# A change to a kernel

A Trainium2 kernel in raw Bass. Each change is traced through the code before it is run; then its result is given, and at the end why.

## The inputs

From the reference program:

~~~python
kernel_name = 'mk_rec_standalone_d1_rec_r8_0dc4d7'
~~~

The reference program's inputs, by name, type and shape:

~~~text
r_x_idx: int32 [2048, 26]
L0_rec_embed_table: float32 [26, 12500, 16]
L0_rec_w1_table: float32 [26, 12500]
L0_rec_w1_bias: float32 [1]
L0_rec_mlp_w1: float32 [416, 400]
L0_rec_mlp_b1: float32 [400]
L0_rec_mlp_w2: float32 [400, 400]
L0_rec_mlp_b2: float32 [400]
L0_rec_mlp_w3: float32 [400, 1]
L0_rec_mlp_b3: float32 [1]
L0_rec_cin_w0: float32 [128, 26, 26]
L0_rec_cin_w1: float32 [128, 128, 26]
L0_rec_cin_w2: float32 [128, 128, 26]
L0_rec_lin_w: float32 [384, 1]
L0_rec_lin_b: float32 [1]
~~~

## The kernel

This version passes the check below. Parts that the changes do not touch are left out, as marked.

~~~python
from contextlib import ExitStack
import numpy as np
import concourse.bass as bass
from concourse import mybir
F32 = mybir.dt.float32
F32R = mybir.dt.float32r
F16 = mybir.dt.float16
I32 = mybir.dt.int32
ALU = mybir.AluOpType
ACT = mybir.ActivationFunctionType
AX = mybir.AxisListType
P = 128
BANK = 512
QUAD = BANK // P
GROUPS = (9, 9, 8)
LOOKS = 4
FIRST_LOOK = 2
LATER = 2
EARLY = 18
PER_UNIT = 2
COLS = 98
WIDE = 26
SHARES = 4
def look_tables():
    rows = np.arange(P)[:, None] + P * np.arange(SHARES)[None, :]
    return rows.astype(np.float32), np.broadcast_to(np.arange(WIDE, dtype=np.float32), (P, WIDE))
def pair_tables(f_all, one, low, lin_row):
    first = [sum(GROUPS[:g]) for g in range(3)]
    within = [(first[g] + i, first[g] + j) for g in range(3) for i in range(GROUPS[g]) for j in range(i, GROUPS[g])]
    cross = [(first[g] + i, first[h] + j) for g, h in ((0, 1), (0, 2), (1, 2))
             for i in range(GROUPS[g]) for j in range(GROUPS[h])]
    nw = len(within)
    place = {p: n for n, p in enumerate(within)}
    columns = within + [None, cross[-1]] + cross[:-1] + [(x,) for x in range(f_all)]
    pick = np.zeros((P, 2, len(columns)), np.float32)
    for e in range(2):
        for c, pair in enumerate(columns):
            if pair is None:
                pick[one, e, c] = 1.0
            else:
                for x in pair:
                    pick[f_all * e + x, e, c] = 1.0
                    pick[low + f_all * e + x, e, c] = 1.0
    to_sq = np.zeros((P, 3, P), np.float32)
    for g in range(3):
        for i in range(GROUPS[g]):
            for j in range(GROUPS[g]):
                a, b = sorted((first[g] + i, first[g] + j))
                row = i * GROUPS[g] + j
                if a == b:
                    to_sq[row, g, place[a, a]] = 1.0
                else:
                    to_sq[row, g, place[a, b]] = 0.5
                    to_sq[row, g, place[a, a]] = -0.5
                    to_sq[row, g, place[b, b]] = -0.5
    cross_sq = np.zeros((P, 2, P), np.float32)
    for n, (a, b) in enumerate(cross):
        for x in (a, b):
            cross_sq[n % P, n // P, place[x, x]] = -0.5
    cross_sq[(len(cross) - 1) % P, 1, P - 1] = 0.5
    put = np.zeros((P, lin_row + f_all), np.float32)
    for x in range(f_all):
        put[x, lin_row + x] = 1.0
    fm = np.zeros((P, 5), np.float32)
    for g in range(3):
        n = GROUPS[g]
        fm[0:n * n, g] = 0.5 * (1.0 - np.eye(n)).reshape(-1)
    fm[:, 3] = 1.0
    fm[0:len(cross) - P, 4] = 1.0
    flat = [np.eye(P, dtype=np.float32), to_sq, cross_sq, put, fm, *look_tables()]
    return pick.reshape(P, -1), np.concatenate([x.reshape(P, -1) for x in flat], axis=1)
def deepfm_cin_kernel(nc, x_idx, rows, w1_bias, mlp_w1, mlp_b1, mlp_w2, mlp_b2, mlp_w3, mlp_b3,
                      cin_w0, cin_w1, cin_w2, lin_w, lin_b, out):
    N, F = x_idx.shape
    R = rows.shape[1]
    D = R - 1
    V = rows.shape[0] // F
    K = cin_w0.shape[0]
    H = mlp_w1.shape[1]
    T = N // P
    HALF = F // 2
    N1, N2, N3 = GROUPS
    F2, F3 = N1, N1 + N2
    NW = sum(n * (n + 1) // 2 for n in GROUPS)
    ROW1 = NW
    NROW = NW + 1
    ORD = [N1 * N1, N2 * N2, N3 * N3]
    X12, X13, X23 = N1 * N2, N1 * N3, N2 * N3
    NX_ = X12 + X13 + X23
    WO = [0, ORD[0], ORD[0] + ORD[1]]
    XO = sum(ORD)
    LINO = XO + NX_
    NCOL = LINO + F
    NC = 3
    LIN = 96
    CK = [P, P, LIN + F]
    NQ = 4
    NU = NQ * NC
    NX = 2
    NPROD = NX + NU
    RING = 3
    C8 = D // 2
    XR = 2 * F
    ONE = XR
    LO = 64
    XK = LO + XR
    HR = H - 3 * P
    REST = LO + HR + 1
    HALF_P = P // 2
    LAST = V - COLS * (P - 1)
    YCOL = BANK - T
    assert COLS * P >= V > COLS * (P - 1) and WIDE * SHARES >= COLS and WIDE * R <= YCOL and K * F <= 2 * COLS * R
    assert K == P and XR < LO and NROW < P and NX_ - P - 1 == LIN and D == 16 and N % P == 0 and F == sum(GROUPS) and X12 <= P
    with ExitStack() as ctx:
        def sb(name, shape, dt=F32):
            return ctx.enter_context(nc.sbuf_tensor(name, shape, dt))
        def psum(name):
            return ctx.enter_context(nc.psum_tensor(name, [P, BANK], F32))
        def sem(name):
            return ctx.enter_context(nc.semaphore(name))
        BLOCKS = (("y12", 0, 0, WO[1], True, N2, N1, N2),
                  ("y12", 0, X12, XO + X12 + X13, True, N2, N1, N3),
                  ("y12", 1, X12 + X13, XO + X12, False, N1, N2, N3),
                  ("y13", 0, 0, WO[2], True, N3, N1, N3),
                  ("y13", 2, X13, XO, False, N1, N3, N2),
                  ("y23", 1, 0, WO[2], True, N3, N2, N3))
        pick_np, tables_np = pair_tables(F, ONE, LO, LIN)
        pick_dram = nc.inline_tensor(pick_np, name="pick_table").ap()
        tables_dram = nc.inline_tensor(tables_np, name="weight_tables").ap()
        idx_raw = sb("idx_raw", [P, T, F], I32)
        idx_wrap = sb("idx_wrap", [P, T, F])
        row_base = sb("row_base", [P, F], I32)
        row_ix = idx_raw
        EMB = 3
        emb = [sb(f"emb{t}", [P, F, R]) for t in range(EMB)]
        by_pos = sb("by_pos", [P, D, F])
        xt = [sb(f"xt{b}", [P, C8, P], F32R) for b in range(2)]
        x32 = [sb(f"x32_{b}", [XK, 4, P]) for b in range(2)]
        z_hi = sb("z_hi", [P, NC, BANK], F32R)
        z_lo = sb("z_lo", [P, NC, BANK], F32R)
        room_a = sb("room_a", [P, F * F + F * (F + 1)])
        left = room_a[:, 0:2 * BANK].rearrange("p (q n) -> p q n", q=2)
        folded = room_a[:, 2 * BANK:2 * BANK + P]
        sums = sb("sums", [P, 3 * BANK])
        acc = [sums[:, q * BANK:(q + 1) * BANK] for q in range(2)]
        prod_sum = sums[:, 2 * BANK:3 * BANK]
        pick = sb("pick", [P, 2, sum(CK)], F32R)
        tables = sb("tables", [P, tables_np.shape[1]])
        o = P
        ident = tables[:, 0:P]
        to_sq = tables[:, o:o + 3 * P].rearrange("p (g w) -> p g w", g=3)
        o += 3 * P
        cross_sq = tables[:, o:o + 2 * P].rearrange("p (c w) -> p c w", c=2)
        o += 2 * P
        put = tables[:, o:o + LIN + F]
        o += LIN + F
        fm = tables[:, o:o + 5]
        o += 5
        share_row = tables[:, o:o + SHARES]
        o += SHARES
        place = tables[:, o:o + WIDE]
        w0 = room_a[:, 0:F * F].rearrange("p (f g) -> p f g", g=F)
        LW = COLS * R
        w1_space = sb("w1_space", [P, 2 * LW])
        w1 = w1_space[:, 0:K * F].rearrange("p (k f) -> p k f", f=F)
        m1_space = sb("m1_space", [P, 2 * LW])
        m1_raw = m1_space[:, 0:C8 * H].rearrange("p (c h) -> p c h", h=H)
        look_raw = [space[:, LW * i:LW * (i + 1)] for space in (w1_space, m1_space) for i in range(2)]
        look_hi = [sb(f"look_hi{i}", [P, LW], F32R) for i in range(LOOKS)]
        look_lo = [sb(f"look_lo{i}", [P, LW], F32R) for i in range(LOOKS)]
        look_step1 = sb("look_step1", [P, T, LOOKS])
        look_step2 = sb("look_step2", [P, T, LOOKS])
        look_v = sb("look_v", [P, T, LOOKS])
        look_row = sb("look_row", [P, T, LOOKS])
        look_col = sb("look_col", [P, T, LOOKS])
        look_share = sb("look_share", [P, T, LOOKS])
        look_key = sb("look_key", [P, T, LOOKS])
        look_place = sb("look_place", [P, T, LOOKS])
        KEY_TILES = T - FIRST_LOOK - 1
        key_first = sb("key_first", [P, LOOKS, P], F16)
        key_row = w1_space[:, 0:KEY_TILES * LOOKS * P // 2].bitcast(F16).rearrange("p (t i n) -> p t i n", i=LOOKS, n=P)
        key_t = sb("key_t", [T * LOOKS, P], F16)
        one_hot = [sb(f"one_hot{b}", [P, SHARES, P], F32R) for b in range(2)]
        w2 = sb("w2", [P, K, F])
        lin = sb("lin", [P, 3])
        m_lin2 = sb("m_lin2", [P, F + 1])
        b_a = room_a[:, F * F:].rearrange("p (f g) -> p f g", g=F + 1)
        assert LINO + NCOL <= 3 * BANK
        ap_ = sums[:, 0:LINO]
        bp = sums[:, LINO:LINO + NCOL]
        y12 = m1_space[0:X12, 0:NX_]
        y13 = m1_space[0:X13, NX_:NX_ + X13 + X23]
        y23 = m1_space[0:X23, NX_ + X13 + X23:NX_ + X13 + 2 * X23]
        yl = m1_space[0:F, LW:LW + 2 * NX_]
        t_moved = sb("t_moved", [X12, 2, N3])
        t_own = sb("t_own", [X12, N3])
        t_part = sb("t_part", [X12, N3])
        t_pad = sb("t_pad", [X12, LIN + F])
        w2_space = w2[:].rearrange("p k f -> p (k f)")
        moved = w2_space[:, 0:3 * NCOL].rearrange("p (g c) -> p g c", g=3)
        total = w2_space[:, 3 * NCOL:6 * NCOL].rearrange("p (g c) -> p g c", g=3)
        by_row = sb("by_row", [P, 6, P])
        zw_hi = sb("zw_hi", [P, NC, P], F32R)
        zw_lo = sb("zw_lo", [P, NC, P], F32R)
        zt_hi = sb("zt_hi", [P, 2, LO + XR + LO], F32R)
        zt_lo = sb("zt_lo", [P, 2, LO + XR + LO], F32R)
        m1_hi = sb("m1_hi", [P, C8, H], F32R)
        m1_lo = sb("m1_lo", [P, C8 // 2, H], F32R)
        x_two = sb("x_two", [P, C8 // 2, P], F32R)
        m2_raw = w2_space[:, 0:4 * H].rearrange("p (c h) -> p c h", h=H)
        m2_hi = sb("m2_hi", [P, 3, H], F32R)
        m2_lo = sb("m2_lo", [P, 3, H], F32R)
        m2_rest = sb("m2_rest", [REST, H], F32R)
        w3_all = sb("w3_all", [P, H])
        h1 = sb("h1", [P, 3 * P + REST])
        h1t_hi = sb("h1t_hi", [P, 3, P], F32R)
        h1t_lo = sb("h1t_lo", [P, 3, P], F32R)
        h1t_rest = sb("h1t_rest", [REST, P], F32R)
        h2w3 = by_row[:].rearrange("p n w -> p (n w)")[:, 0:H]
        first_all = sb("first_all", [P, F])
        mlp_out = sb("mlp_out", [P, T])
        first = sb("first", [P, T])
        partial = sb("partial", [P, T])
        bias3 = sb("bias3", [P, 3])
        bias = sb("bias", [P, 1])
        y = sb("y", [P, T])
        ones = sb("ones", [P, 1])
        y_dram = [nc.dram_tensor(f"y{n}_scratch", (BLOCKS[n][5] * GROUPS[BLOCKS[n][1]] * BLOCKS[n][6] * BLOCKS[n][7],),
                                 F32).ap() for n in range(len(BLOCKS))]
        yl_dram = nc.dram_tensor("yl_scratch", (F, 2 * NX_), F32).ap()
        key_dram = nc.dram_tensor("key_scratch", (T * LOOKS, P), F16).ap()
        ps_s = [psum(f"ps_s{c}") for c in range(RING)]
        ps_t = psum("ps_t")
        ps_q = [psum("ps_q0"), psum("ps_q1")]
        ps_mlp = psum("ps_mlp")
        ps_y = psum("ps_y")
        idx0_in, idx_in, ix_step, ix_ready = sem("idx0_in"), sem("idx_in"), sem("ix_step"), sem("ix_ready")
        base_ready, tables_in, pick_in = sem("base_ready"), sem("tables_in"), sem("pick_in")
        m2_zeroed, m1_lo_zeroed = sem("m2_zeroed"), sem("m1_lo_zeroed")
        m1_zeroed, const_ready, moved_zeroed = sem("m1_zeroed"), sem("const_ready"), sem("moved_zeroed")
        w2_in, w1_in, w0_in = [sem(f"w2_in{h}") for h in range(2)], [sem(f"w1_in{h}") for h in range(2)], sem("w0_in")
        lin_in, m1_in, m2_in, small_in = sem("lin_in"), sem("m1_in"), sem("m2_in"), sem("small_in")
        m_done, m_copied, b_done, b_copied = sem("m_done"), sem("m_copied"), sem("b_done"), sem("b_copied")
        ap_ready, bp_ready = sem("ap_ready"), sem("bp_ready")
        t_copied = sem("t_copied")
        y_blocks, yl_block, s_blocks = sem("y_blocks"), sem("yl_block"), sem("s_blocks")
        y_copied, y_stored = sem("y_copied"), [sem(f"y_stored{n}") for n in range(7)]
        moved_in, t_in = [sem(f"moved_in{g}") for g in range(3)], sem("t_in")
        t_step, total_ready = sem("t_step"), sem("total_ready")
        by_row_done, by_row_copied = sem("by_row_done"), sem("by_row_copied")
        za_done, zlin_done = sem("za_done"), sem("zlin_done")
        zw_hi_ready, zw_lo_ready = sem("zw_hi_ready"), sem("zw_lo_ready")
        zt_hi_ready, zt_lo_ready = sem("zt_hi_ready"), sem("zt_lo_ready")
        m1_hi_ready, m2_hi_ready = sem("m1_hi_ready"), sem("m2_hi_ready")
        m1_lo_ready, m2_lo_ready, bias_ready = sem("m1_lo_ready"), sem("m2_lo_ready"), sem("bias_ready")
        look_zeroed, look_in, look_step = sem("look_zeroed"), [sem(f"look_in{i}") for i in range(LOOKS)], sem("look_step")
        look_hi_ready, look_lo_ready = sem("look_hi_ready"), sem("look_lo_ready")
        keys_out, keys_copied, keys_stored = sem("keys_out"), sem("keys_copied"), sem("keys_stored")
        keys_first_in, keys_in = sem("keys_first_in"), [sem(f"keys_in{b}") for b in range(2)]
        one_hot_ready, rows_out = sem("one_hot_ready"), sem("rows_out")
        look_masked, looked = sem("look_masked"), sem("looked")
        gathered = [sem(f"gathered{t}") for t in range(T)]
        gathered_late = sem("gathered_late")
        by_pos_ready = sem("by_pos_ready")
        filled = sem("filled")
        hi_ready = sem("hi_ready")
        lo_ready = sem("lo_ready")
        x_two_ready = sem("x_two_ready")
        x32_ready = sem("x32_ready")
        quad_done, q_bank_free = sem("quad_done"), sem("q_bank_free")
        third_done, prod_ready, y_done = sem("third_done"), sem("prod_ready"), sem("y_done")
        tri_prod, tri_added, prod_added, folds = sem("tri_prod"), sem("tri_added"), sem("prod_added"), sem("folds")
        h1_zeroed = sem("h1_zeroed")
        h1_done, h1_ready, h1t_done = sem("h1_done"), sem("h1_ready"), sem("h1t_done")
        h1t_hi_ready, h1t_lo_ready = sem("h1t_hi_ready"), sem("h1t_lo_ready")
        h2_done, mlp_done, row_sums = sem("h2_done"), sem("mlp_done"), sem("row_sums")
        partial_ready, y_ready, out_stored = sem("partial_ready"), sem("y_ready"), sem("out_stored")
        def by_row_ps(n):
            return (ps_mlp, ps_y)[n // 4][:, n % 4 * P:(n % 4 + 1) * P]
        def x_no(t, h):
            return NPROD * t + h
        def s_no(t, u):
            return NPROD * t + NX + u
        def looks(t):
            return LOOKS if FIRST_LOOK <= t < T else 0
        def look_no(t, i):
            return LOOKS * (t - FIRST_LOOK) + i
        def look_at(t, slot):
            n = LOOKS * t + slot - LATER
            return (FIRST_LOOK + n // LOOKS, n % LOOKS) if 0 <= n < look_no(T, 0) else None
        def looked_by(t):
            return min(max(LOOKS * t + 1 - LATER, 0), look_no(T, 0))
        LOOK_SPLIT = {3: 0, 5: 1, 7: 2, 9: 3}
        ROWS = {0: 0, 3: 1, 6: 2, 9: 3}
        KEYS = {4: 1, 6: 2, 9: 3}
        PICKED = {3: 0, 6: 1, 9: 2}
        CONSTS = 15
        WARM, WARM_FIRST, WARM_LAST = 8, 4, (4, 4)
        MOVES = [3 + 2, 2 + 2, 1 + 2]
        block = ctx.enter_context(nc.Block())
        def leave(eng, n):
            name, g, c0, col, ab, n_b, n_c, n_d = BLOCKS[n]
            n_a, here = GROUPS[g], {"y12": y12, "y13": y13, "y23": y23}[name]
            run = n_c * n_d
            order = [[run, n_a], [n_a * run, n_b]] if ab else [[run, n_b * n_a]]
            eng.dma_start(bass.AP(y_dram[n].tensor, y_dram[n].offset, order + [[1, run]]),
                          here[:, c0:c0 + run]).then_inc(y_stored[n], 16)
        def move(eng, n):
            name, g, c0, col, ab, n_b, n_c, n_d = BLOCKS[n]
            n_a = GROUPS[g]
            eng.wait_ge(y_stored[n], 16)
            eng.dma_start(moved[0:n_a * n_c, g, col:col + n_b * n_d].rearrange("p (b d) -> p b d", d=n_d),
                          bass.AP(y_dram[n].tensor, y_dram[n].offset,
                                  [[n_d, n_a * n_c], [n_a * n_c * n_d, n_b], [1, n_d]])).then_inc(moved_in[g], 16)
        def move_lin(eng, g, col, n, row, offset, st_a):
            n_a = GROUPS[g]
            eng.dma_start(moved[0:n_a * n_a, g, LINO + col:LINO + col + n],
                          bass.AP(yl_dram.tensor, yl_dram.offset + row * 2 * NX_ + offset,
                                  [[st_a, n_a], [2 * NX_, n_a], [1, n]])).then_inc(moved_in[g], 16)
        @block.sync
        def _(sp):
            by_tile = x_idx.rearrange("(p t) f -> p t f", t=T)
            sp.dma_start(idx_raw[:, 0:1, :], by_tile[:, 0:1, :]).then_inc(idx0_in, 16)
            sp.dma_start(idx_raw[:, 1:T, :], by_tile[:, 1:T, :]).then_inc(idx_in, 16)
            for h in range(2):
                ls = slice(HALF_P * h, HALF_P * (h + 1))
                sp.dma_start(w2[0:HALF_P, ls], cin_w2[0:HALF_P, ls]).then_inc(w2_in[h], 16)
            sp.wait_ge(w2_in[0], 16 * 2)
            for h in range(2):
                ls = slice(HALF_P * h, HALF_P * (h + 1))
                sp.dma_start(w1[0:HALF_P, ls], cin_w1[0:HALF_P, ls]).then_inc(w1_in[h], 16)
                if h == 0:
                    sp.wait_ge(m1_zeroed, 1)
                    sp.dma_start(m1_raw[0:XR, :, :], mlp_w1.rearrange("(c k) h -> k c h", k=XR)).then_inc(m1_in, 16)
                    sp.dma_start(m1_raw[ONE:ONE + 1, C8 - 2, :], mlp_b1.rearrange("(o h) -> o h", o=1)).then_inc(m1_in, 16)
            sp.dma_start(w0, cin_w0).then_inc(w0_in, 16)
            sp.dma_start(tables[:], tables_dram).then_inc(tables_in, 16)
            sp.dma_start(pick[:].rearrange("p e c -> p (e c)").bitcast(F32), pick_dram).then_inc(pick_in, 16)
            for n, copies in enumerate((1, 1, 1, 2, 2, 3)):
                sp.wait_ge(y_copied, copies)
                leave(sp, n)
            sp.wait_ge(moved_zeroed, 1)
            move(sp, 0)
            move(sp, 1)
            sp.wait_ge(y_stored[6], 16)
            move_lin(sp, 0, F2, N2, 0, 0, N2)
            move_lin(sp, 0, F3, N3, 0, X12, N3)
            move(sp, 2)
            move(sp, 4)
            W = 2 * NX_
            sp.dma_start(t_moved[:, 0, :], bass.AP(yl_dram.tensor, yl_dram.offset + F2 * W + X12,
                                                   [[N3, N1], [W, N2], [1, N3]])).then_inc(t_in, 16)
            sp.dma_start(t_moved[:, 1, :], bass.AP(yl_dram.tensor, yl_dram.offset + X12 + X13,
                                                   [[W, N1], [N3, N2], [1, N3]])).then_inc(t_in, 16)
            sp.wait_ge(keys_copied, 1)
            sp.dma_start(key_dram, key_t[:]).then_inc(keys_stored, 16)
            for g in range(3):
                sp.wait_ge(moved_in[g], 16 * MOVES[g])
            sp.wait_ge(keys_stored, 16)
            sp.dma_start(key_first[:].rearrange("p i n -> p (i n)"),
                         key_dram[LOOKS * FIRST_LOOK:LOOKS * (FIRST_LOOK + 1), :].rearrange(
                             "r n -> (r n)").partition_broadcast(P)).then_inc(keys_first_in, 16)
            sp.wait_ge(look_zeroed, 1)
            for i in range(LOOKS):
                if i == 2:
                    sp.wait_ge(m2_zeroed, 1)
                    sp.dma_start(m2_raw[:, 0:3, :], mlp_w2[0:3 * P, :].rearrange("(c k) h -> k c h", k=P)).then_inc(m2_in, 16)
                    for r in (0, 32, LO):
                        sp.dma_start(m2_raw[r:r + HR, 3, :], mlp_w2[3 * P:H, :]).then_inc(m2_in, 16)
                    for r in (32, LO):
                        sp.dma_start(m2_raw[r + HR:r + HR + 1, 3, :], mlp_b2.rearrange("(o h) -> o h", o=1)).then_inc(m2_in, 16)
                    sp.wait_ge(look_zeroed, 2)
                    for n in range(3, 6):
                        sp.wait_ge(y_stored[n], 16)
                at = (F - LOOKS + i) * V
                for r, r_end in ((0, 112), (112, P - 1)):
                    sp.dma_start(look_raw[i][r:r_end, :], rows[at + r * COLS:at + r_end * COLS, :].rearrange(
                        "(p c) r -> p (c r)", c=COLS)).then_inc(look_in[i], 16)
                sp.dma_start(look_raw[i][P - 1:P, 0:LAST * R], rows[at + (P - 1) * COLS:at + V, :].rearrange(
                    "(p c) r -> p (c r)", c=LAST)).then_inc(look_in[i], 16)
            sp.wait_ge(look_lo_ready, 2)
            o = FIRST_LOOK + 1
            for n, (a, b) in enumerate(((o, o + 2), (o + 2, T))):
                sp.dma_start(key_row[:, a - o:b - o].rearrange("p t i n -> p (t i n)"),
                             key_dram[LOOKS * a:LOOKS * b, :].rearrange("r n -> (r n)").partition_broadcast(P)
                             ).then_inc(keys_in[n], 16)
            sp.wait_ge(y_ready, 1)
            sp.dma_start(out.rearrange("(p t) o -> p (t o)", t=T), y[:]).then_inc(out_stored, 16)
            sp.wait_ge(out_stored, 16)
        @block.gpsimd
        def _(pool):
            pool.iota(row_base[:], pattern=[[V, F]], base=0, channel_multiplier=0).then_inc(base_ready, 1)
            SETUP_STEPS = {16: (m_done, 1), 22: (b_done, 1), 34: (s_blocks, 1), 41: (by_row_done, 1), 47: (za_done, 1)}
            for t in range(T):
                if t < 2:
                    pool.wait_ge(ix_ready, t + 1)
                if t >= EMB:
                    pool.wait_ge(by_pos_ready, 2 * (t - EMB + 1))
                    pool.wait_ge(row_sums, t - EMB + 1)
                for f in range(F - looks(t)):
                    if F * t + f in SETUP_STEPS:
                        signal, value = SETUP_STEPS[F * t + f]
                        pool.wait_ge(signal, value)
                    if t >= EMB - 1 and f and f % PER_UNIT == 0:
                        behind = s_no(t - EMB, NC + f // PER_UNIT - 1) if t >= EMB else s_no(0, f // PER_UNIT)
                        pool.wait_ge(hi_ready, behind + 1)
                    pool.indirect_dma_start(emb[t % EMB][:, f, :], None, rows,
                                            bass.IndirectOffsetOnAxis(row_ix[:, t, f:f + 1], 0)
                                            ).then_inc(gathered[t] if t < T - 1 or f < EARLY else gathered_late, 16)
        def within(mat, g, width):
            n, s = GROUPS[g], sum(GROUPS[:g])
            base = mat
            return bass.AP(base.tensor, base.offset + s * width + s, [list(base.ap)[0], [width, n], [1, n]])
        def across(mat, g, h, width, swapped=False):
            n, m = GROUPS[g], GROUPS[h]
            s, r = sum(GROUPS[:g]), sum(GROUPS[:h])
            off, st = (r * width + s, [[1, n], [width, m]]) if swapped else (s * width + r, [[width, n], [1, m]])
            return bass.AP(mat.tensor, mat.offset + off, [list(mat.ap)[0]] + st)
        ACROSS = ((0, 1, 0, X12), (0, 2, X12, X13), (1, 2, X12 + X13, X23))
        @block.scalar
        def _(act):
            for c in (2, 1, 0):
                act.dma_start(lin[:, c:c + 1], lin_w[c * K:(c + 1) * K, :]).then_inc(lin_in, 16)
            act.wait_ge(idx0_in, 16)
            for h in range(2):
                ls = slice(HALF_P * h, HALF_P * (h + 1))
                act.dma_start(w2[HALF_P:P, ls], cin_w2[HALF_P:P, ls]).then_inc(w2_in[h], 16)
            act.wait_ge(w2_in[0], 16 * 2)
            for h in range(2):
                ls = slice(HALF_P * h, HALF_P * (h + 1))
                act.dma_start(w1[HALF_P:P, ls], cin_w1[HALF_P:P, ls]).then_inc(w1_in[h], 16)
            act.wait_ge(lin_in, 16 * 3)
            act.activation(m_lin2[:, F:F + 1], lin[:, 1:2], ACT.Copy).then_inc(m_copied, 1)
            act.wait_ge(m_done, 1)
            act.activation(m_lin2[:, 0:F], ps_y[:, 0:F], ACT.Copy).then_inc(m_copied, 1)
            act.dma_start(w3_all[:], mlp_w3.rearrange("h o -> (o h)").partition_broadcast(P)).then_inc(small_in, 16)
            for c, v in enumerate((w1_bias, mlp_b3, lin_b)):
                act.dma_start(bias3[:, c:c + 1], v.partition_broadcast(P)).then_inc(small_in, 16)
            act.wait_ge(m1_in, 16 * 2)
            act.activation(m1_hi[0:LO], m1_raw[0:LO], ACT.Copy).then_inc(m1_hi_ready, 1)
            act.activation(m1_hi[LO:XK], m1_raw[0:XR], ACT.Copy).then_inc(m1_hi_ready, 1)
            act.wait_ge(w0_in, 16)
            for g in range(3):
                act.activation(ap_[:, WO[g]:WO[g] + ORD[g]].rearrange("p (i j) -> p i j", j=GROUPS[g]),
                               within(w0, g, F), ACT.Copy).then_inc(ap_ready, 1)
            def sum_first(t):
                act.activation(first_all[:], emb[t % EMB][:, :, D], ACT.Copy,
                               accum_out=first[:, t:t + 1]).then_inc(row_sums, 1)
            def copy_last_early():
                act.wait_ge(gathered[T - 1], 16 * EARLY)
                act.wait_ge(looked, look_no(T - 1, LOOKS))
                for fs in (slice(0, EARLY), slice(F - LOOKS, F)):
                    act.activation(by_pos[:, :, fs], emb[(T - 1) % EMB][:, fs, 0:D].rearrange("p f d -> p d f"), ACT.Copy)
            def copy_last_late():
                fs = slice(EARLY, F - LOOKS)
                act.wait_ge(gathered_late, 16 * (F - LOOKS - EARLY))
                act.activation(by_pos[:, :, fs], emb[(T - 1) % EMB][:, fs, 0:D].rearrange("p f d -> p d f"),
                               ACT.Copy).then_inc(by_pos_ready, 2)
            def copy_by_position(t):
                act.wait_ge(gathered[t], 16 * (F - looks(t)))
                if looks(t):
                    act.wait_ge(looked, look_no(t, LOOKS))
                act.activation(by_pos[:], emb[t % EMB][:, :, 0:D].rearrange("p f d -> p d f"),
                               ACT.Copy).then_inc(by_pos_ready, 2)
            def x_high(t, h):
                act.wait_ge(filled, x_no(t, h) + 1)
                ps = ps_s[x_no(t, h) % RING][0:XR, :].rearrange("p (c n) -> p c n", c=4)
                act.activation(xt[t % 2][0:XR, 4 * h:4 * h + 4, :], ps, ACT.Copy).then_inc(hi_ready, 1)
            def x_pairs(t):
                act.activation(x_two[0:XR], xt[t % 2][0:XR, 0:C8:2, :].bitcast(F32), ACT.Copy)
                act.activation(x_two[LO:XK], xt[t % 2][0:XR, 1:C8:2, :].bitcast(F32), ACT.Copy).then_inc(x_two_ready, 1)
            def x_full(t, h):
                act.wait_ge(lo_ready, x_no(t, h) + 1)
                act.activation(x32[t % 2][LO * h:LO * h + XR],
                               ps_s[x_no(t, h) % RING][0:XR, :].rearrange("p (c n) -> p c n", c=4),
                               ACT.Copy).then_inc(x32_ready, 1)
            def square(t, u):
                q, c = divmod(u, NC)
                ps, k = ps_s[s_no(t, u) % RING], (P, P, LIN)[c]
                act.wait_ge(filled, s_no(t, u) + 1)
                act.activation(z_hi[0:k, c, :], ps[0:k, :], ACT.Square)
                if c == 2:
                    act.activation(z_hi[LIN:LIN + F, c, :], ps[LIN:LIN + F, :], ACT.Copy)
                if c == 0 and not (t == T - 1 and u == 0):
                    if NQ * t + q >= 2:
                        act.wait_ge(prod_ready, NQ * t + q - 1)
                    act.activation(left[0:k, q % 2, :], ps[0:k, :], ACT.Square)
                act.activation(ps[0:k, :], ps[0:k, :], ACT.Square).then_inc(hi_ready, 1)
            def hidden1(t):
                act.wait_ge(h1_done, t + 1)
                if t == 0:
                    act.wait_ge(const_ready, CONSTS)
                act.activation(h1[:, 0:H], ps_mlp[:, 0:H], ACT.Relu)
                act.activation(h1[:, 3 * P + 32:3 * P + 96 - 32 + HR].rearrange("p (a b) -> p a b", b=HR)[:, 0:3:2, :],
                               ps_mlp[:, 3 * P:H].unsqueeze(1).to_broadcast([P, 2, HR]),
                               ACT.Relu).then_inc(h1_ready, 1)
            def hidden1_high(t):
                act.wait_ge(h1t_done, t + 1)
                act.activation(h1t_rest[:], ps_mlp[0:REST, 3 * P:BANK], ACT.Copy)
                act.activation(h1t_hi[:], ps_mlp[:, 0:3 * P].rearrange("p (c n) -> p c n", c=3),
                               ACT.Copy).then_inc(h1t_hi_ready, 1)
            def look_high(i):
                act.wait_ge(look_in[i], 48)
                act.activation(look_hi[i][:], look_raw[i][:], ACT.Copy).then_inc(look_hi_ready, 1)
            def second_high():
                act.wait_ge(m2_in, 16 * 6)
                act.activation(m2_hi[:], m2_raw[:, 0:3, :], ACT.Copy).then_inc(m2_hi_ready, 1)
                act.activation(m2_rest[:], m2_raw[0:REST, 3, :], ACT.Copy).then_inc(m2_hi_ready, 1)
            def tile(t):
                for u in range(NC, NU):
                    if u == NU - 2 and t + 1 < T - 1:
                        copy_by_position(t + 1)
                    square(t, u)
                    if u == NU - 1 and t + 1 == T - 1:
                        copy_last_early()
                        copy_last_late()
                    if t == 0 and u in LOOK_SPLIT:
                        look_high(LOOK_SPLIT[u])
                    if t == 0 and u == 8:
                        second_high()
                    if u == 5:
                        hidden1(t)
                    if u == 7:
                        hidden1_high(t)
            def start_tile(t):
                x_high(t, 0)
                x_high(t, 1)
                x_full(t, 0)
                square(t, 0)
                x_full(t, 1)
                square(t, 1)
                square(t, 2)
                x_pairs(t)
                sum_first(t)
            act.wait_ge(b_done, 1)
            for h in range(2):
                act.activation(b_a[:, HALF * h:HALF * (h + 1), :],
                               ps_q[h][:, 0:HALF * (F + 1)].rearrange("p (f g) -> p f g", g=F + 1),
                               ACT.Copy).then_inc(b_copied, 1)
            act.wait_ge(b_copied, 2)
            for g in range(3):
                act.activation(bp[:, WO[g]:WO[g] + ORD[g]].rearrange("p (i j) -> p i j", j=GROUPS[g]),
                               within(b_a, g, F + 1), ACT.Copy).then_inc(bp_ready, 1)
            act.activation(bp[:, LINO:NCOL], b_a[:, :, F], ACT.Copy).then_inc(bp_ready, 1)
            act.wait_ge(y_blocks, 1)
            act.activation(y12, ps_mlp[0:X12, 0:NX_], ACT.Copy).then_inc(y_copied, 1)
            act.wait_ge(y_blocks, 2)
            act.activation(y13, ps_y[0:X13, 0:X13 + X23], ACT.Copy).then_inc(y_copied, 1)
            act.activation(y23, ps_y[0:X23, X13 + X23:X13 + 2 * X23], ACT.Copy).then_inc(y_copied, 1)
            act.wait_ge(yl_block, 1)
            act.activation(yl, ps_s[2][0:F, 0:2 * NX_], ACT.Copy).then_inc(y_copied, 1)
            act.wait_ge(y_copied, 4)
            act.dma_start(yl_dram, yl).then_inc(y_stored[6], 16)
            act.activation(t_own[:], ps_y[0:X12, BANK - N3:BANK], ACT.Copy).then_inc(t_copied, 1)
            act.wait_ge(keys_out, 1)
            act.activation(key_t[:], ps_s[0][0:T * LOOKS, 0:P], ACT.Copy).then_inc(keys_copied, 1)
            copy_by_position(0)
            act.wait_ge(moved_zeroed, 1)
            move(act, 3)
            move(act, 5)
            act.wait_ge(y_stored[6], 16)
            move_lin(act, 1, 0, N1, F2, NX_, N1)
            move_lin(act, 1, F3, N3, F2, X12 + X13, N3)
            move_lin(act, 2, 0, N1, F3, NX_ + X12, N1)
            move_lin(act, 2, F2, N2, F3, NX_ + X12 + X13, N2)
            x_high(0, 0)
            x_high(0, 1)
            x_full(0, 0)
            x_full(0, 1)
            act.wait_ge(by_row_done, 1)
            for n, k in enumerate(ORD + [F, P, NX_ - P]):
                w = NW if n == 3 else NROW
                act.activation(by_row[0:k, n, 0:w], by_row_ps(n)[0:k, 0:w], ACT.Copy).then_inc(by_row_copied, 1)
            for c, k in ((1, P), (2, LIN)):
                act.activation(zw_hi[0:k, c, 0:NROW], by_row_ps(c + 3)[0:k, 0:NROW], ACT.Copy,
                               scale=0.5).then_inc(zw_hi_ready, 1)
            act.wait_ge(t_step, 2)
            act.wait_ge(const_ready, CONSTS)
            for e in range(2):
                c = LO + F * e + F3
                act.activation(zt_hi[0:X12, e, c:c + N3], t_pad[:, LIN + F3:LIN + F], ACT.Copy,
                               scale=0.5).then_inc(zt_hi_ready, 1)
            act.wait_ge(zlin_done, 1)
            act.activation(zw_hi[LIN:LIN + F, 2, 0:NW], ps_q[0][LIN:LIN + F, 0:NW], ACT.Copy).then_inc(zw_hi_ready, 1)
            square(0, 0)
            square(0, 1)
            act.wait_ge(za_done, 1)
# ... lines 588 to 596 left out
        def _(dve):
            dve.wait_ge(base_ready, 1)
            for n, ts in enumerate((slice(0, 1), slice(1, T))):
                dve.wait_ge(idx_in if n else idx0_in, 16)
                dve.tensor_scalar(idx_wrap[:, ts], idx_raw[:, ts], 0.0, float(V), ALU.is_lt,
                                  ALU.mult).then_inc(ix_step, 1)
# ... lines 603 to 609 left out
            MAGIC = 12582912.0
# ... lines 611 to 668 left out
            def x_low(t, h):
                dve.wait_ge(hi_ready, x_no(t, h) + 1)
                dve.tensor_tensor(xt[t % 2][LO:XK, 4 * h:4 * h + 4, :],
                                  ps_s[x_no(t, h) % RING][0:XR, :].rearrange("p (c n) -> p c n", c=4),
                                  xt[t % 2][0:XR, 4 * h:4 * h + 4, :].bitcast(F32),
                                  ALU.subtract).then_inc(lo_ready, 1)
            def z_low(t, u):
                k = CK[u % NC]
                dve.wait_ge(hi_ready, s_no(t, u) + 1)
                ps = ps_s[s_no(t, u) % RING][0:k, :]
                z = dve.tensor_tensor(z_lo[0:k, u % NC, :], ps, z_hi[0:k, u % NC, :].bitcast(F32), ALU.subtract)
                if t == T - 1 and u == 0:
                    dve.wait_ge(prod_ready, NQ * t - 1)
                    dve.tensor_scalar(left[0:k, 0, :], ps, 1.0, None, ALU.mult).then_inc(lo_ready, 1)
                else:
                    z.then_inc(lo_ready, 1)
            def times_left(t, q):
                dve.wait_ge(quad_done, NQ * t + q + 1)
                ps = ps_q[q % 2][0:NROW, :]
                dve.tensor_tensor(ps if q else acc[0][0:NROW, :], ps, left[0:NROW, q % 2, :],
                                  ALU.mult).then_inc(prod_ready, 1)
                if q == 0:
                    dve.nop().then_inc(q_bank_free, 1)
            def sum_of(q):
                return acc[q % 2] if q < NQ - 1 else prod_sum
            def add_product(t, q):
                dve.wait_ge(prod_ready, NQ * t + q + 1)
                if q == 3:
                    dve.wait_ge(tri_added, t + 1)
                    dve.wait_ge(q_bank_free, NQ * t + q)
                    if t:
                        dve.wait_ge(folds, t)
                dve.tensor_tensor(sum_of(q)[0:NROW, :], ps_q[q % 2][0:NROW, :], acc[(q - 1) % 2][0:NROW, :],
                                  ALU.add).then_inc(q_bank_free, 1)
            def times_third(t):
                dve.wait_ge(third_done, t + 1)
                dve.tensor_tensor(ps_t[0:XK, :], ps_t[0:XK, :], x32[t % 2][:].rearrange("p c n -> p (c n)"),
                                  ALU.mult).then_inc(tri_prod, 1)
            def add_third(t):
                s = acc[(NQ - 2) % 2][0:XK, :]
                dve.wait_ge(tri_prod, t + 1)
                dve.wait_ge(q_bank_free, NQ * t + NQ - 1)
                dve.tensor_tensor(s, ps_t[0:XK, :], s, ALU.add).then_inc(tri_added, 1)
            def fold(t):
                dve.wait_ge(q_bank_free, NQ * t + NQ)
                if t:
                    dve.wait_ge(y_done, t)
                dve.tensor_reduce(folded[0:NROW, :], prod_sum[0:NROW, :].rearrange("p (j n) -> p n j", j=QUAD), AX.X,
                                  ALU.add).then_inc(folds, 1)
            def hidden1_low(t):
                dve.wait_ge(h1t_hi_ready, t + 1)
                dve.tensor_tensor(h1t_rest[0:HR], ps_mlp[0:HR, 3 * P:BANK], h1t_rest[0:HR].bitcast(F32),
                                  ALU.subtract)
                dve.tensor_tensor(h1t_lo[:], ps_mlp[:, 0:3 * P].rearrange("p (c n) -> p c n", c=3),
                                  h1t_hi[:].bitcast(F32), ALU.subtract).then_inc(h1t_lo_ready, 1)
            def hidden2(t):
                dve.wait_ge(h2_done, t + 1)
                dve.scalar_tensor_tensor(h2w3, ps_mlp[:, 0:H], 0.0, w3_all[:], ALU.max, ALU.mult,
                                         accum_out=mlp_out[:, t:t + 1]).then_inc(mlp_done, 1)
# ... lines 728 to 775 left out
            def second_low():
                dve.wait_ge(m2_hi_ready, 2)
                dve.tensor_tensor(m2_lo[:], m2_raw[:, 0:3, :], m2_hi[:].bitcast(F32), ALU.subtract).then_inc(m2_lo_ready, 1)
                dve.tensor_tensor(m2_rest[32:32 + HR + 1], m2_raw[32:32 + HR + 1, 3, :],
                                  m2_rest[32:32 + HR + 1].bitcast(F32), ALU.subtract).then_inc(m2_lo_ready, 1)
            def look_low(i):
                dve.wait_ge(look_hi_ready, i + 1)
                dve.tensor_tensor(look_lo[i][:], look_raw[i][:], look_hi[i][:].bitcast(F32),
                                  ALU.subtract).then_inc(look_lo_ready, 1)
            def keys_to_one_hot(t, i):
                if i == 0 and t == FIRST_LOOK:
                    dve.wait_ge(keys_first_in, 16)
                elif i == 0 and t in (FIRST_LOOK + 1, FIRST_LOOK + 3):
                    dve.wait_ge(keys_in[(t - FIRST_LOOK) // 2], 16)
                n = look_no(t, i)
                keys = key_first[:, i:i + 1, :] if t == FIRST_LOOK else key_row[:, t - FIRST_LOOK - 1, i:i + 1, :]
                if n >= 2:
                    dve.wait_ge(rows_out, n - 1)
                dve.tensor_tensor(one_hot[n % 2][:], keys.to_broadcast([P, SHARES, P]),
                                  share_row.unsqueeze(2).to_broadcast([P, SHARES, P]),
                                  ALU.is_equal).then_inc(one_hot_ready, 1)
# ... lines 797 to 851 left out
            for t in range(T):
                tile(t)
                if t + 1 < T - 1:
                    start_tile(t + 1)
                elif t + 1 < T:
                    start_last()
            dve.wait_ge(third_done, T)
# ... lines 859 to 875 left out
        def _(pe):
# ... lines 877 to 895 left out
            def swapped(mat, c, n, m):
                return mat[:, c:c + n * m].rearrange("p (a b) -> p b a", b=m)
            pe.matmul(ps_mlp[0:X12, 0:NX_], ap_[:, X1:X2], bp[:, X1:XE], start=True, stop=False)
            pe.matmul(ps_mlp[0:X12, X12:NX_], bp[:, X1:X2], ap_[:, X2:XE], start=False, stop=True).then_inc(y_blocks, 1)
# ... lines 900 to 919 left out
            def ring_bank(k):
                if k >= RING:
                    pe.wait_ge(lo_ready, k - RING + 1)
                return ps_s[k % RING]
            def x_half(t, h):
                ps = ring_bank(x_no(t, h))
                pe.wait_ge(by_pos_ready, 2 * t + h + 1)
                for c in range(4):
                    d = 2 * (4 * h + c)
                    mm = pe.transpose(ps[0:XR, c * P:(c + 1) * P],
                                      by_pos[:, d:d + 2, :].rearrange("p d f -> p (d f)"), ident)
                mm.then_inc(filled, 1)
            def picked(t, u):
                q, c = divmod(u, NC)
                h, e = divmod(q, 2)
                ps = ring_bank(s_no(t, u))
                if u in (1, 2):
                    pe.wait_ge(x32_ready, 2 * t + u)
                if c == 0:
                    pe.wait_ge(lo_ready, x_no(t, h) + 1)
                pe.matmul(ps[0:CK[c], :], pick[:, e, c * P:c * P + CK[c]], xt[t % 2][:, 4 * h:4 * h + 4, :],
                          start=True, stop=True).then_inc(filled, 1)
# ... lines 942 to 966 left out
            def sum_products(t):
                if looked_by(t + 1):
                    pe.wait_ge(looked, looked_by(t + 1))
                pe.wait_ge(folds, t + 1)
                pe.matmul(ps_y[:, YCOL + t:YCOL + t + 1], folded[0:NROW, :], ones[0:NROW, :],
                          start=True, stop=True).then_inc(y_done, 1)
            def sum_last():
                t = T - 1
                pe.wait_ge(looked, look_no(T - 1, LOOKS))
                parts = ((acc[(NQ - 2) % 2], NROW, q_bank_free, NQ * T - 1), (acc[1], XK, tri_added, T),
                         (prod_sum, NROW, prod_ready, NQ * T))
                for n, (mat, k, signal, value) in enumerate(parts):
                    pe.wait_ge(signal, value)
                    for j in range(QUAD):
                        mm = pe.matmul(ps_y[:, YCOL + t:YCOL + t + 1], mat[0:k, j * P:(j + 1) * P], ones[0:k, :],
                                       start=(n == 0 and j == 0), stop=(n == 2 and j == QUAD - 1))
                mm.then_inc(y_done, 1)
            def keep_warm(ps, times):
                for n in range(times):
                    pe.matmul(ps[:, 0:H], m1_hi[0:XK, 0, 0:P], m1_hi[0:XK, 1, :], start=True, stop=True)
            def hidden1_whole(t):
                if t:
                    pe.wait_ge(mlp_done, t)
                x = xt[t % 2]
                pe.wait_ge(lo_ready, x_no(t, 1) + 1)
                for c in range(C8):
                    pe.matmul(ps_mlp[:, 0:H], x[0:XK, c, :], m1_hi[0:XK, c, :], start=(c == 0), stop=False)
            def hidden1(t):
                if t == 0:
                    pe.wait_ge(m1_lo_ready, 2)
                if t < T - 1:
                    hidden1_whole(t)
                pe.wait_ge(x_two_ready, t + 1)
                for c in range(C8 // 2):
                    mm = pe.matmul(ps_mlp[:, 0:H], x_two[0:XK, c, :], m1_lo[0:XK, c, :], start=False,
                                   stop=(c == C8 // 2 - 1))
                mm.then_inc(h1_done, 1)
            def hidden1_transposed(t):
                pe.wait_ge(h1_ready, t + 1)
                for c, k in ((0, P), (1, P), (2, P), (3, REST)):
                    mm = pe.transpose(ps_mlp[0:k, c * P:(c + 1) * P], h1[:, c * P:c * P + k], ident)
                mm.then_inc(h1t_done, 1)
            def hidden2(t):
                if t == 0:
                    pe.wait_ge(m2_hi_ready, 2)
                    pe.wait_ge(m2_lo_ready, 2)
                pe.wait_ge(h1t_lo_ready, t + 1)
                for c in range(3):
                    pe.matmul(ps_mlp[:, 0:H], h1t_lo[:, c, :], m2_hi[:, c, :], start=(c == 0), stop=False)
                    pe.matmul(ps_mlp[:, 0:H], h1t_hi[:, c, :], m2_lo[:, c, :], start=False, stop=False)
                    pe.matmul(ps_mlp[:, 0:H], h1t_hi[:, c, :], m2_hi[:, c, :], start=False, stop=False)
                mm = pe.matmul(ps_mlp[:, 0:H], h1t_rest[:], m2_rest[:], start=False, stop=True)
                mm.then_inc(h2_done, 1)
# ... lines 1020 to 1038 left out
            for n, col, k in blocks:
                if n != 3:
                    o, j = by_row_ps(n)[0:k, ROW1:NROW], n if n < 3 else n - 1
                    pe.matmul(o, ap_[:, col:col + k], lin[:, 0:1], start=(n % 4 == 0), stop=False)
                    pe.matmul(o, ident[0:k, 0:k], fm[0:k, j:j + 1], start=False, stop=False)
# ... lines 1044 to 1068 left out
            for t in range(T):
                after = t + 1 if t + 1 < T else None
                for u in range(NU):
                    more = after is not None and after < T - 1
# ... lines 1073 to 1091 left out
                if after is None:
                    sum_last()
                elif after < T - 1:
                    hidden2(t)
                    picked(after, 1)
                    picked(after, 2)
                else:
                    hidden2(t)
                    free = ring_bank(s_no(after, 0))
# ... lines 1101 to 1108 left out
def kernel(**inputs):
# ... lines 1110 to 1123 left out
    args = [nc.dram_tensor(k, a.shape, mybir.dt.from_np(a.dtype), kind="ExternalInput").ap() for k, a in arrays.items()]
    out = nc.dram_tensor("out", (arrays["x_idx"].shape[0], 1), F32, kind="ExternalOutput").ap()
    deepfm_cin_kernel(nc, *args, out)
    return run_bass_kernel_spmd(nc, [arrays], core_ids=[0]).results[0]["out"]
~~~

## The check

Each version is built for the chip and then run in the instruction-level simulator with its race detector on. The run must end, and the outputs must be finite and agree with the reference within bounds. A version can fail by a data race, a semaphore race, a deadlock, NaN or inf, wrong values, a read of memory that it has not written, or a refusal by the build. The simulator fills memory that was never written with NaN and refuses most reads of bytes that still belong to an earlier tile.

## Change 1, to the kernel above

~~~diff
--- before.py
+++ after.py
@@ -18,6 +18,7 @@
 LATER = 2
 EARLY = 18
 PER_UNIT = 2
+IN_FLIGHT = 2
 COLS = 98
 WIDE = 26
 SHARES = 4
@@ -404,6 +405,14 @@
                     if t >= EMB - 1 and f and f % PER_UNIT == 0:
                         behind = s_no(t - EMB, NC + f // PER_UNIT - 1) if t >= EMB else s_no(0, f // PER_UNIT)
                         pool.wait_ge(hi_ready, behind + 1)
+                    if F * t + f >= IN_FLIGHT + 16:
+                        landed = f - IN_FLIGHT + 1
+                        if landed <= 0:
+                            pool.wait_ge(gathered[t - 1], 16 * (F - looks(t - 1) + landed))
+                        elif t < T - 1 or landed <= EARLY:
+                            pool.wait_ge(gathered[t], 16 * landed)
+                        else:
+                            pool.wait_ge(gathered_late, 16 * (landed - EARLY))
                     pool.indirect_dma_start(emb[t % EMB][:, f, :], None, rows,
                                             bass.IndirectOffsetOnAxis(row_ix[:, t, f:f + 1], 0)
                                             ).then_inc(gathered[t] if t < T - 1 or f < EARLY else gathered_late, 16)
~~~

### Trace

1. Hunks.
   - Hunk 1 adds the integer `IN_FLIGHT = 2`, with no buffer.
   - Hunk 2 adds, in the `gpsimd` gather loop and before each `indirect_dma_start`, one wait on `gathered[t - 1]`, `gathered[t]` or `gathered_late`, once `F * t + f >= 18`. It adds no memory access, bank, shape or operand.

2. Values in use. `GROUPS = (9, 9, 8)` and the assert `F == sum(GROUPS)` give F = 26. `looks(t)` is 0 for t below 2 and 4 from t = 2 on, so tiles 0 and 1 issue 26 gathers and later tiles issue 22. Each gather increments by 16.

3. Can a wait name more than was issued?
   - t=0, f=18: `landed` is 17, so the wait is `gathered[0] >= 272`. Gathers 0..17 are issued, worth 288.
   - t=1, f=0: `landed` is -1, so the wait is `gathered[0] >= 16 * 25 = 400` of 416. At f=1 it is 416 of 416.
   - t=1, f=2: `landed` is 1, so `gathered[1] >= 16` with two gathers issued.
   - t=3, f=0: `F - looks(2) - 1` is 21, so 336 of 352.
   - Last tile: f=19 gives `landed` 18, so `gathered[T - 1] >= 288`, the whole of `EARLY`. f=20 gives `gathered_late >= 16` with f=18 and f=19 issued. f=21 gives 32 with three issued.

   Every wait is for gathers already issued.

4. Deadlock? A gather's completion needs no later instruction, and the new waits sit on `pool` behind the gathers they count. They delay the `hi_ready`, `by_pos_ready` and `row_sums` cycle without adding an edge to an unissued instruction. The maxima in step 3 close this.

5. Memory? The destination `emb[t % EMB][:, f, :]` and the offsets `row_ix[:, t, f:f + 1]` are unchanged. The reuse waits `pool.wait_ge(by_pos_ready, 2 * (t - EMB + 1))` and `row_sums` still precede each reused tile. No wait was removed, so no new unordered access or unwritten read arises.

6. Which increments can satisfy a new wait? Take t=0, f=18. The 18 gathers 0..17 all carry `.then_inc(gathered[t] ..., 16)` on `gathered[0]`, and the line asks for 17 of them: `pool.wait_ge(gathered[t], 16 * landed)`. Does anything make gather 17 land after gather 16? The earlier pool waits before f=18 on this tile (`ix_ready`, `m_done` at 16) do not wait on any gather. From 0 to 17, nothing has waited on `gathered[0]` at all, so all 18 may be in flight.

7. Does the one pool queue order them? The Trainium skill, on DMA, says that two DMAs through one engine start in order but may complete their writes otherwise, and that nothing orders the 16 engines. It also says that with two DMAs sharing a semaphore, a threshold for the earlier can be reached by the later one's engine increments; it advises one semaphore per in-flight slot. So 272 of 288 can be met by gathers 0..16, or by a mix containing some of 17's sixteen increments. That is a wait different increments can meet.

8. Middle trip: t=1, f=10 waits `gathered[1] >= 144` with ten gathers issued, 160. The wait at f=9 asked for 128, leaving gather 8 and gather 9 possibly in flight; either may supply the count. The same ambiguity recurs on nearly every trip. Only exact totals escape: f=1 of a tile (416 of 416 for tile 0), and `gathered[T - 1] >= 288` once `gathered_late` takes over.

9. Do the printed waits already do this? `act.wait_ge(gathered[t], 16 * (F - looks(t)))` takes the full total. `copy_last_early` takes 288, with later gathers moved to `gathered_late`. `look_in[i]` is 48 for three DMAs, `m2_in` is `16 * 6` for six, and `moved_in` uses the totals in `MOVES`. `w2_in`, `w1_in`, `keys_in` and `y_stored` are split. Partial DMA counts on a semaphore with another increment outstanding appear first in the added lines.

10. Does harmlessness excuse it? The new wait only throttles, and no data is read on its strength; numbers would stay right. The fault is in the wait itself, which the race detector judges apart from values. The skill does not say how the detector treats several gathers of one pool queue, so some doubt remains.

11. Weighing. Deadlock, memory and legality close in steps 3 to 5. The fault met first should be the wait `gathered[0] >= 272` at t=0, f=18, present on every schedule since no line orders the 18 gathers' increments. The forecast is a semaphore race. A pass would require the detector to take one queue's gathers as completing in order.

Verdict before the run: it fails with a semaphore race (chance of passing: 17 in 100).

### Result

The version failed with a semaphore race.

~~~text
SemaphoreRace: Pool (I-189) waits for semaphore $176 gathered0 >= 272, which can be met by Pool (I-134) (incremented it to 16), Pool (I-137) (incremented it to 32), Pool (I-140) (incremented it to 48), Pool (I-143) (incremented it to 64), Pool (I-146) (incremented it to 80), Pool (I-149) (incremented it to 96), Pool (I-152) (incremented it to 112), Pool (I-155) (incremented it to 128), Pool (I-158) (incremented it to 144), Pool (I-161) (incremented it to 160), Pool (I-164) (incremented it to 176), Pool (I-167) (incremented it to 192), Pool (I-170) (incremented it to 208), Pool (I-173) (incremented it to 224), Pool (I-176) (incremented it to 240), Pool (I-179) (incremented it to 256), Pool (I-183) (incremented it to 272) and also by Pool (I-137) (incremented it to 32), Pool (I-140) (incremented it to 48), Pool (I-143) (incremented it to 64), Pool (I-146) (incremented it to 80), Pool (I-14
~~~

## Trying a fix

Steps 6 to 8 found it. I-189 is the t=0, f=18 wait, `gathered0 >= 272`; seventeen increments, I-134 to I-183, meet it, as does a set starting at I-137, where the cut message breaks off. `landed` must count every gather issued, in all three branches, once per `IN_FLIGHT`.

~~~diff
--- before.py
+++ after.py
@@ -406,6 +406,6 @@
                         behind = s_no(t - EMB, NC + f // PER_UNIT - 1) if t >= EMB else s_no(0, f // PER_UNIT)
                         pool.wait_ge(hi_ready, behind + 1)
-                    if F * t + f >= IN_FLIGHT + 16:
-                        landed = f - IN_FLIGHT + 1
+                    if f % IN_FLIGHT == 0 and F * t + f >= IN_FLIGHT + 16:
+                        landed = f
                         if landed <= 0:
                             pool.wait_ge(gathered[t - 1], 16 * (F - looks(t - 1) + landed))
~~~

The first wait becomes 288 with 18 gathers issued; tile boundaries ask for 416 or 352, and the late wait for 32 of 32. Every later increment is issued after its wait, and at most two gathers are in flight once draining starts. Tile lengths 26 and 22 and `EARLY` are even, so no pair straddles a boundary. No new cycle arises, since the waits name issued gathers only; a second hidden fault is the small remaining risk. Chance of passing: 94 in 100.

The patched version passed the check.

The run confirms that exact totals remove the race; it was not on a chip, and no hunk was tested alone. The patch cures the fault but adds more order than needed: both gathers of a pair land before the next pair starts, so the change's overlap of a new gather with the previous one is lost at each pair boundary. The cause's "`landed` must count every gather issued" is too strong: separate semaphores per in-flight slot would also serve.

## Why change 1 failed

A wait on a semaphore that only DMAs raise may leave an increment uncounted only if that increment is ordered after the wait, or after the increments it counts. The increment of gather 17 was ordered after neither when the wait at t=0, f=18 asked for 272. The message shows that other increments can meet this wait, and the Trainium skill's DMA page gives the mechanism. Before the change, the printed `act` waits on these semaphores took full totals.

On a chip only the throttle would open early, since the data reads wait on full totals: the checker objects (not run).

The trace in hindsight. Steps 6 and 7 decided it and hold. Step 9's "appear first in the added lines" covers only printed waits; `small_in` and `t_in`, among others, have consumers in left-out lines. Step 10's open doubt is settled: the detector does not take gathers of one Pool queue as completing in order. Steps 3 to 5, against deadlock and memory faults, follow from the code; the failing run stopped before testing them, and the patched version, with other thresholds on the same semaphores, ran to the end.

To carry over. When a throttle waits for all but the newest DMAs on a shared semaphore, compare each threshold with everything issued on it by then. A smaller threshold can be met by a later DMA's increments, unless that DMA was issued only after the counted ones had landed, or each in-flight slot has its own semaphore.
